# A change to a kernel

A Trainium2 kernel in raw Bass. Each change is traced through the code before it is run; then its result is given, and at the end why.

## The inputs

From the reference program:

~~~python
kernel_name = 'mk_pixart_resid_d4_seqx_r8_f18e18'
~~~

The reference program's inputs, by name, type and shape:

~~~text
x: float32 [4, 512, 128]
ctx_1024: float32 [4, 77, 128]
condB_pt: float32 [4]
condB_tau: float32 [4]
fside_BxS2_0: float32 [4, 77]
_lenS2: int32 [4]
L0_xcond_W_a: float32 [128, 128]
L0_xcond_W_c: float32 [128, 256]
L0_ffn_gw: float32 [128, 32]
L0_ffn_gb: float32 [32]
L0_ffn_w1: float32 [32, 128, 64]
L0_ffn_b1: float32 [32, 64]
L0_ffn_w3: float32 [32, 128, 64]
L0_ffn_b3: float32 [32, 64]
L0_ffn_w2: float32 [32, 64, 128]
L0_ffn_b2: float32 [32, 128]
L0_ffn_sw1: float32 [128, 128]
L0_ffn_sb1: float32 [128]
L0_ffn_sw3: float32 [128, 128]
L0_ffn_sb3: float32 [128]
L0_ffn_sw2: float32 [128, 128]
L0_ffn_sb2: float32 [128]
L1_xcond_Wq: float32 [128, 128]
L1_xcond_bq: float32 [128]
L1_xcond_Wk: float32 [128, 128]
L1_xcond_bk: float32 [128]
L1_xcond_Wv: float32 [128, 128]
L1_xcond_bv: float32 [128]
L1_xcond_Wo: float32 [128, 128]
L1_xcond_bo: float32 [128]
L1_ffn_router_w: float32 [8, 128]
L1_ffn_w1: float32 [8, 128, 512]
L1_ffn_w2: float32 [8, 512, 128]
L2_xcond_Wq: float32 [128, 128]
L2_xcond_bq: float32 [128]
L2_xcond_Wk: float32 [128, 128]
L2_xcond_bk: float32 [128]
L2_xcond_Wv: float32 [128, 128]
L2_xcond_bv: float32 [128]
L2_xcond_Wo: float32 [128, 128]
L2_xcond_bo: float32 [128]
L2_ffn_controller: float32 [128, 16, 4]
L2_ffn_f1: float32 [128, 16, 4, 64]
L2_ffn_f2: float32 [16, 4, 64, 128]
L2_ffn_bias: float32 [16, 4, 64]
L3_xcond_W_a: float32 [128, 128]
L3_xcond_W_c: float32 [128, 256]
L3_ffn_Wr: float32 [128, 8]
L3_ffn_br: float32 [8]
L3_ffn_ln_g: float32 [128]
L3_ffn_ln_b: float32 [128]
L3_ffn_W1: float32 [8, 128, 512]
L3_ffn_b1: float32 [8, 512]
L3_ffn_W2: float32 [8, 512, 128]
L3_ffn_b2: float32 [8, 128]
~~~

## The kernel

This version passes the check below. Parts that the changes do not touch are left out, as marked.

~~~python
import numpy as np
from contextlib import ExitStack
import concourse.bass as bass
from concourse import mybir
BATCH, SEQ, D, KEYS = 4, 512, 128, 77
P = 128
TPC = SEQ // P
NT = BATCH * TPC
E0, F0 = 32, 64
PAIRS = E0 // 2
E1, F1 = 8, 512
FC = F1 // P
HEADS, DK = 16, 8
ES, FS, GRP = 64, 64, 16
GPT = P // GRP
NG = NT * GPT
CHOICES = {1: 2, 3: 1}
SCATTERED = {1: 16 * TPC * CHOICES[1], 3: 16 * TPC * (CHOICES[1] + CHOICES[3])}
BLOCKS = {l: NT * k + E1 - 1 for l, k in CHOICES.items()}
GROUPS_OF_BLOCKS = {l: -(-b // 4) for l, b in BLOCKS.items()}
MAX_ROWS = 4 * max(GROUPS_OF_BLOCKS.values()) * P
# ... lines 22 to 27 stand in the diff
SMALL = [("ctxT", P, BK), ("pt", P, BATCH), ("tau", P, BATCH), ("delta", 1, BK)]
for _l in (0, 3):
    SMALL += [(f"waT{_l}", P, P), (f"wcT{_l}", P, 2 * P)]
for _l in (1, 2):
    SMALL += [(f"w{_n}T{_l}", P, P) for _n in "qkvo"]
    SMALL += [(f"b{_n}{_l}", P, 1) for _n in "qk"] + [(f"b{_n}{_l}", 1, P) for _n in "vo"]
SMALL += [("gw", P, E0), ("gb", 1, E0), ("b1_0", P, PAIRS), ("b3_0", P, PAIRS), ("b2_0", E0, P),
          ("sw1", P, P), ("sw3", P, P), ("sw2", P, P), ("sb1", P, 1), ("sb3", P, 1), ("sb2", P, 1),
          ("rwT", P, E1), ("ctrl", P, 2 * ES), ("bias2", P, ES // 2), ("wr", P, E1), ("br", 1, E1),
          ("b1_3", P, E1 * FC), ("lng", P, 1), ("lnb", P, 1)]
OFFSET, _at = {}, 0
for _n, _r, _c in SMALL:
    OFFSET[_n] = (_at, _r, _c)
    _at += _c
SMALL_COLS = _at
FIRST_COLS = OFFSET["waT3"][0]
WINDOW_ATT, GATED, HEADS_ATT, TOPK, CHOICE = range(5)
LAYERS = [(WINDOW_ATT, 0), (GATED, 0), (HEADS_ATT, 1), (TOPK, 1), (HEADS_ATT, 2), (CHOICE, 2),
          (WINDOW_ATT, 3), (TOPK, 3)]
CHOICE_AHEAD = 3
DVE_SCALED = {0, 4 * 3 + 2, 4 * 3 + 3, 4 * 4, 4 * 7, 4 * 7 + 1, 4 * 7 + 2, 4 * 7 + 3}
NORM_BUFFERS = 3
BUSY_LOAD, BUSY_NORM = 8, 9
VALUE_BANKS = {1: (5, 6, 2), 2: (0, 1, 2)}
TURN_AT, BACK_AT, GATES_AT = 2, 5, 12
ROUTE_AT, CHOOSE_STEPS = 4, 6
STEPS, BIAS_AT, SPREAD_RING = PAIRS + 1, 8, 8
A_BANKS, C_BANKS = (0, 1, 4), (2, 3, 5)
STRIPS, PER_STRIP = 4, HEADS // 4
PIECE = 103
PIECES = 3
KEYS_STRIP = PIECE * PIECES
ROUNDS = [[(0, 0), (1, 0), (2, 0)], [(3, 0), (0, 1), (1, 1)], [(2, 1), (3, 1), (0, 2)], [(1, 2), (2, 2), (3, 2)]]
SPLITS = 3
AUX = SPLITS * PER_STRIP + SPLITS
PREPS = [("KT", 1, 0), ("KT", 2, 0)] + [("aux", 0, c) for c in range(BATCH)]
PREP_AT = (0, 1, 8, 9, 10, 11)
VALUE_PREPS = {l: [("V", l, i) for i in range(PIECES)] for l in (1, 2)}
ROWS3 = BK + 4 * P + E1
def build(nc, x_in, small_in, lens_in, w13_in, w2_in, l1w1_in, l1w2_in, f1_in, f2_in, l3w1_in,
# ... lines 68 to 72 left out
    with ctx:
# ... lines 74 to 122 left out
        ones_b = sb("ones_b", [P, P], bf16)
# ... lines 124 to 220 left out
        gates_dram = [nc.dram_tensor(f"gates{c}", (E0, SEQ), f32).ap() for c in range(BATCH)]
# ... lines 222 to 225 left out
        BANKS = ctx.enter_context(nc.psum_tensor("banks", [P, 8, 512], f32))
        PS = [BANKS[:, i, :] for i in range(8)]
        bank_full = [sem(f"bank_full{i}") for i in range(8)]
        bank_free = [sem(f"bank_free{i}") for i in range(8)]
        SCORES_T, SCORES, SCORES_B, OUTS = "scoresT", "scores", "scoresB", "outs"
        GROUPS = {SCORES_T: (0, 1, 2), SCORES: (3, 4), SCORES_B: (0, 1), OUTS: (5, 6)}
        group_full = {g: sem(f"{g}_full") for g in GROUPS}
        group_free = {g: sem(f"{g}_free") for g in GROUPS}
        done_before = {1: 0, 3: BLOCKS[1] - GROUPS_OF_BLOCKS[1]}
        turn = {}
        fillings = {b: 0 for b in [*range(8), *GROUPS]}
        vacated = {}
        def claim(pe, bank, key):
            if bank in vacated:
                pe.wait_ge(*vacated[bank])
            fillings[bank] += 1
            vacated[bank] = (bank_free[bank], fillings[bank])
            turn[key] = (bank_full[bank], bank_free[bank], fillings[bank], PS[bank])
            return PS[bank]
        def claim_group(pe, group, key):
            for at in {vacated[b] for b in GROUPS[group] if b in vacated}:
                pe.wait_ge(*at)
            fillings[group] += 1
            for b in GROUPS[group]:
                vacated[b] = (group_free[group], fillings[group])
            turn[key] = (group_full[group], group_free[group], fillings[group], None)
        def full(eng, key):
            has, _, n, bank = turn[key]
            eng.wait_ge(has, n)
            return bank
        def drained(eng, key):
            _, left, n, _ = turn[key]
            eng.wait_ge(left, n)
        def chunk(c):
            return slice(c * SEQ, (c + 1) * SEQ)
        def tile_(t):
            return slice(t * P, (t + 1) * P)
        def normed_rows(n):
            return XR[:, n % BATCH] if layers[n // BATCH][0] in (TOPK, CHOICE) else XN[:, n % 2]
        def scaled_rows(n):
            return sem(f"ln_scaled{n // BATCH}"), TPC * (n % BATCH + 1)
        def group_of(c, k):
            return SCORES_B if c == 0 and k % 2 else SCORES
        block = ctx.enter_context(nc.Block())
        @block.tensor
# ... lines 271 to 278 stand in the diff
                last.then_inc(bank_full[7], 1)
            pe.wait_ge(sem("ident_ready"), 2)
            pe.wait_ge(sem("first_loaded"), 16)
            pe.wait_ge(sem("ones_ready"), 1)
            def window_prep(l, b):
                bank = claim(pe, b, ("Mk", l))
                mm(bank[:, 0:BK], small(f"waT{l}"), small("ctxT")).then_inc(bank_full[b], 1)
                bank = claim(pe, b + 1, ("Vw", l))
                for i in range(BATCH):
                    last = mm(bank[0:KEYS, tile_(i)], small("ctxT")[:, i * KEYS:(i + 1) * KEYS],
# ... lines 289 to 299 stand in the diff
                if what == "KT":
                    last = mm(bank[:, 0:BK], small(f"wkT{l}"), small("ctxT"))
                elif what == "V":
                    if l == 1 and i == 0:
                        pe.wait_ge(sem("ctx4_ready"), 1)
                        pe.wait_ge(sem("delta_ready"), 1)
                    bv = rows3[:, BK + (l + 1) * P:BK + (l + 2) * P]
                    mm(bank[0:PIECE, :].rearrange("p (c n) -> p c n", c=BATCH), ones_b[0:96, 0:PIECE],
                       bv.unsqueeze(1).to_broadcast([96, BATCH, P]), stop=False)
                    for c in range(BATCH):
                        last = mm(bank[0:PIECE, tile_(c)], ctx4[:, c, i * PIECE:(i + 1) * PIECE], small(f"wvT{l}"),
                                  start=False, stop=c == BATCH - 1)
                else:
                    if i == 0:
                        pe.wait_ge(sem("delta_ready"), 1)
                        pe.wait_ge(sem("masks_ready"), 1)
                    last = mm(bank[:, 0:PER_STRIP * KEYS], place3[:], rows3[:, i * KEYS:(i + 1) * KEYS].unsqueeze(1)
                              .to_broadcast([96, PER_STRIP, KEYS]))
                last.then_inc(bank_full[b], 1)
            def window_layer(s, l):
                def front(c):
                    n = 4 * s + c
                    if c or not s:
# ... lines 323 to 328 stand in the diff
                    for t in range(TPC):
                        last = mm(bank[:, t * KEYS:(t + 1) * KEYS], XNT[:, tile_(4 * c + t)],
                                  Mk[l][:, c * KEYS:(c + 1) * KEYS])
                    last.then_inc(bank_full[b], 1)
# ... lines 333 to 338 stand in the diff
                    last.then_inc(bank_full[b], 1)
# ... lines 340 to 345 stand in the diff
                    for t in range(TPC):
                        mm(bank[:, tile_(t)], eT[:, c % 2, tile_(t)], Vw[l][:, c, :], stop=False)
                        last = mm(bank[:, tile_(t)], XNT[:, tile_(4 * c + t)], small(f"wcT{l}")[:, P:2 * P],
                                  start=False)
                    last.then_inc(bank_full[b], 1)
                ahead = layers[s + 1:s + 2] == [(TOPK, 3)]
                logits, count = routing(s + 1, 3)
                gated_next = layers[s + 1:s + 2] == [(GATED, 0)]
                gate_logits, _ = gates(s + 1)
                front(0)
                if s == 0:
                    pe.wait_ge(sem("small_loaded"), 16)
                front(1)
                for i in range(1, BATCH + (3 if ahead else 1)):
                    c = i - 2
# ... lines 361 to 367 stand in the diff
                        logits(c)
# ... lines 369 to 375 stand in the diff
            def gates(s):
                def logits(c):
                    bank = claim(pe, 7, ("lg", s, c))
                    drained(pe, ("xt", 4 * s + c))
                    for t in range(TPC):
                        mm(bank[:, t * E0:(t + 1) * E0], XNT[:, tile_(4 * c + t)], small("gw"), stop=False)
                        last = mm(bank[:, t * E0:(t + 1) * E0], ones_row[:], small("gb"), start=False)
                    last.then_inc(bank_full[7], 1)
                def gatesT(c):
                    bank = claim(pe, 7, ("cwT", s, c))
                    pe.wait_ge(sem("cw_ready"), c + 1)
                    for t in range(TPC):
                        last = nc.tensor.transpose(bank[0:E0, tile_(t)], cw[:, c % 2, t, :], ident[:])
                    last.then_inc(bank_full[7], 1)
                return logits, gatesT
            def gated_back(c):
                bank = claim(pe, 7, ("ob", c))
                drained(pe, ("oT", c))
                for t in range(TPC):
                    last = nc.tensor.transpose(bank[:, tile_(t)], outT[:, tile_(t)], ident[:])
                last.then_inc(bank_full[7], 1)
            def gated_layer(s):
                logits, gatesT = gates(s)
                def up(c, k):
                    xc = XNT[:, chunk(c)]
                    i = k - 1
                    w1 = SLOT[0][:, i * P:(i + 1) * P] if k else small("sw1")
                    w3 = SLOT[0][:, 2048 + i * P:2048 + (i + 1) * P] if k else small("sw3")
                    r = (c * STEPS + k) % 3
                    mm(claim(pe, A_BANKS[r], ("A", c, k))[:], w1, xc).then_inc(bank_full[A_BANKS[r]], 1)
                    mm(claim(pe, C_BANKS[r], ("C", c, k))[:], w3, xc).then_inc(bank_full[C_BANKS[r]], 1)
                def down(c, k):
                    if k == 0:
                        claim(pe, 6, ("oT", c))
                        drained(pe, ("C", c, 0))
                    else:
                        pe.wait_ge(sem("h_ready"), c * PAIRS + k)
                    if c == 0 and k == 1:
                        pe.wait_ge(sem("w2_loaded"), 16)
                    w2 = SLOT[1][:, (k - 1) * P:k * P] if k else small("sw2")
                    last = mm(PS[6][:], w2, H1[:, (c * STEPS + k) % 2, :], start=k == 0, stop=k == PAIRS)
                    last.then_inc(sem("h_used"), 1) if k < PAIRS else last.then_inc(bank_full[6], 1)
                    if k == BIAS_AT:
                        drained(pe, ("cwT", s, c))
                        mm(PS[6][:], small("b2_0"), cwT[:, c % 2, :], start=False, stop=False)
                for c in range(BATCH):
                    for k in range(STEPS):
                        if c == 0 and k == 1:
                            gatesT(0)
                            pe.wait_ge(sem("w13_loaded"), 16)
                        up(c, k)
                        if k == BACK_AT and c:
                            gated_back(c - 1)
                        if c + 1 < BATCH:
                            if k == TURN_AT:
                                prep_xt(4 * s + c + 1)
                            if k == TURN_AT + 1:
                                logits(c + 1)
                            if k == GATES_AT:
                                gatesT(c + 1)
                        elif k == 12:
                            prep_xt(4 * (s + 1))
                        elif k == 13:
                            query(s + 1, layers[s + 1][1], 0)
                        if c + 1 == BATCH and k in PREP_AT:
                            heads_prep(PREPS[PREP_AT.index(k)])
                        if k:
                            down(c, k - 1)
                    down(c, PAIRS)
            def routing(s, l):
                w = CHOICES[l] * E1
                logits_bank, count_bank = (7, 7) if l == 1 else (6, 5)
                def logits(c):
                    n = 4 * s + c
                    if l == 1 and c == BATCH - 1:
                        prep_xt(n)
                    bank = claim(pe, logits_bank, ("rl", s, c))
                    if l == 3:
                        mm(bank[:, 0:TPC * E1].rearrange("p (t e) -> p t e", t=TPC), ones_b[0:96, :],
                           rows3[:, BK + 4 * P:ROWS3].unsqueeze(1).to_broadcast([96, TPC, E1]), stop=False)
                    drained(pe, ("xt", n))
                    for t in range(TPC):
                        last = mm(bank[:, t * E1:(t + 1) * E1], XNT[:, tile_(4 * c + t)],
                                  small("rwT" if l == 1 else "wr"), start=l == 1, stop=l == 1 or t == TPC - 1)
# ... lines 460 to 465 stand in the diff
                    for t in range(TPC):
                        one = ohb[:, t, 0:w]
                        if t + 1 < TPC:
                            mm(out_[:, t + 1:TPC, :], ones_b[:], one.unsqueeze(1).to_broadcast([P, TPC - 1 - t, w]),
                               start=False, stop=False, skip_group_check=True)
                        last = mm(bank[:, TPC * w:(TPC + 1) * w], ones_b[:], one, start=False,
                                  stop=t == TPC - 1, skip_group_check=True)
                    last.then_inc(bank_full[count_bank], 1)
                return logits, count
            def query(s, l, c):
                bank = claim(pe, 7, ("q", s, c))
                drained(pe, ("xt", 4 * s + c))
                mm(bank[:], small(f"wqT{l}"), XNT[:, chunk(c)]).then_inc(bank_full[7], 1)
            def strip(g, rows=32):
                return slice(32 * g, 32 * g + rows)
            def heads_layer(s, l):
                def scores(c, k):
                    group = group_of(c, k)
                    claim_group(pe, group, ("S", s, c, k))
                    b = GROUPS[group][0]
                    if k == 0:
                        drained(pe, ("q", s, c))
                        if c == 0:
                            pe.wait_ge(sem("kbd_ready"), 2)
                            drained(pe, PREPS[-1])
                    for i in range(2):
                        g = 2 * (k % 2) + i
                        mm(PS[b + i][:, 0:PER_STRIP * KEYS], onesm[strip(g, AUX), :],
                           auxw[strip(g, AUX), c, 0:PER_STRIP * KEYS], stop=False)
                    for i in range(2):
                        g = 2 * (k % 2) + i
                        last = mm(PS[b + i][:, 0:PER_STRIP * KEYS], qT[strip(g), c % 3, tile_(k // 2)],
                                  kbd[l][strip(g), c, 0:PER_STRIP * KEYS], start=False)
                    last.then_inc(group_full[group], 1)
                def maxT(c):
                    bank = claim(pe, 7, ("mT", s, c))
                    pe.wait_ge(sem(f"max_split{s}"), c + 1)
                    for t in range(TPC):
# ... lines 504 to 510 stand in the diff
                        piece = slice(p * PIECE, (p + 1) * PIECE)
                        mm(PS[i][0:PIECE, :], auxw[strip(g, AUX), c, piece], MT[strip(g, AUX), c % 2, :], stop=False)
                    for i, (g, p) in enumerate(ROUNDS[r]):
                        piece = slice(p * PIECE, (p + 1) * PIECE)
                        last = mm(PS[i][0:PIECE, :], kbd[l][strip(g), c, piece], qT[strip(g), c % 3, :], start=False)
                    last.then_inc(group_full[SCORES_T], 1)
                def values(c, r):
                    if r == 0:
                        claim_group(pe, OUTS, ("O", s, c))
                        if c == 0:
                            pe.wait_ge(sem("spread_ready"), 1)
                    drained(pe, ("ST", s, c, r))
                    k = (4 * c + r) % 2
                    for i, (g, p) in enumerate(ROUNDS[r]):
                        mm(PS[5][strip(g), :], vbd[l][:, p, c, 32 * g:32 * g + 32], PT[:, k, i, :],
                           start=p == 0, stop=p == PIECES - 1)
                    for q in range(TPC):
                        for i, (g, p) in enumerate(ROUNDS[r]):
                            last = mm(PS[6][strip(g), 0:P], ones_bd[:, p, q, :], PT[:, k, i, tile_(q)],
                                      start=p == 0 and q == 0, stop=p == PIECES - 1 and q == TPC - 1)
                    last.then_inc(sem(f"values_done{s}"), 1)
                def widen(c):
                    pe.wait_ge(sem(f"inv_ready{s}"), c + 1)
                    for q in range(TPC):
                        last = mm(PS[6][:, tile_(q)], spread[:, q, :], inv)
                    last.then_inc(sem(f"widened{s}"), 1)
                def project(c):
                    bank = claim(pe, 7, ("Y", s, c))
                    pe.wait_ge(sem(f"att_ready{s}"), c + 1)
                    bo = rows3[:, BK + (l - 1) * P:BK + l * P]
                    mm(bank.rearrange("p (t n) -> p t n", t=TPC), ones_b[0:96, :],
                       bo.unsqueeze(1).to_broadcast([96, TPC, P]), stop=False)
                    for t in range(TPC):
                        last = mm(bank[:, tile_(t)], attT[:, c % 2, tile_(t)], small(f"woT{l}"), start=False,
                                  stop=t == TPC - 1)
                    last.then_inc(bank_full[7], 1)
                ahead = layers[s + 1:s + 2] == [(TOPK, 1)]
                choice_next = layers[s + 1:s + 2] == [(CHOICE, 2)]
                logits, count = routing(s + 1, 1)
                after_gated = layers[s - 1][0] == GATED
                if after_gated:
                    scores(0, 0)
                    scores(0, 1)
                    gated_back(BATCH - 1)
                    scores(0, 2)
                    scores(0, 3)
                    prep_xt(4 * s + 1)
                    scores(0, 4)
                    scores(0, 5)
                    query(s, l, 1)
                    scores(0, 6)
                    scores(0, 7)
                    for key, b in zip(VALUE_PREPS[l][:2], VALUE_BANKS[l]):
                        heads_prep(key, b)
                    maxT(0)
                    heads_prep(VALUE_PREPS[l][2], VALUE_BANKS[l][2])
                else:
# ... lines 568 to 574 stand in the diff
                        window_prep(3, 5)
                    maxT(0)
                for c in range(BATCH):
                    more, after = c + 1 < BATCH, c + 2 < BATCH
                    turned = c and (ahead or choice_next and c <= CHOICE_AHEAD)
                    late = c == 0 and not after_gated
                    scoresT(c, 0)
                    if more and not late:
                        scores(c + 1, 0)
                    if c:
                        widen(c - 1)
                    if more and not late:
                        scores(c + 1, 1)
                    scoresT(c, 1)
                    if more and not late:
                        scores(c + 1, 2)
                    values(c, 0)
                    if c:
                        project(c - 1)
                    if more and not late:
                        scores(c + 1, 3)
                    if late:
                        prep_xt(4 * s + 1)
                    elif after:
                        prep_xt(4 * s + c + 2)
                    scoresT(c, 2)
                    if ahead and c >= 2:
                        count(c - 2)
# ... lines 603 to 608 stand in the diff
                    values(c, 1)
                    if late:
                        scores(c + 1, 2)
                        scores(c + 1, 3)
                    elif more:
                        scores(c + 1, 5)
                    if after and not late:
                        query(s, l, c + 2)
                    if more and not late:
                        scores(c + 1, 6)
                    scoresT(c, 3)
                    if late:
                        scores(c + 1, 4)
                        scores(c + 1, 5)
                    elif more:
                        scores(c + 1, 7)
                    values(c, 2)
                    if late:
                        scores(c + 1, 6)
# ... lines 628 to 634 stand in the diff
                        values(c, 3)
                        query(s, l, 2)
                    if more:
                        maxT(c + 1)
                    if not late:
                        values(c, 3)
                widen(BATCH - 1)
                if ahead:
                    count(BATCH - 2)
                project(BATCH - 1)
                if ahead:
                    for key, b in zip(VALUE_PREPS[2], VALUE_BANKS[2]):
                        heads_prep(key, b)
                    logits(BATCH - 1)
                    count(BATCH - 1)
            def topk_layer(s, l):
                def rows_in(g):
                    bank = claim(pe, 7, ("XB", s, g))
                    pe.wait_ge(sem(f"rows_loaded{s}_{g % 4}"), 16 * 4 * (g // 4 + 1))
                    for j in range(4):
                        last = nc.tensor.transpose(bank[:, tile_(j)], XB[:, g % 4, j, :], ident[:])
                    last.then_inc(bank_full[7], 1)
                def up(b):
                    bank = claim(pe, b % 4, ("HT", s, b))
                    if b % 4 == 0:
                        drained(pe, ("XB", s, b // 4))
                    pe.wait_ge(sem(f"up_copied{s}"), b + 1)
                    for f in range(FC):
                        last = mm(bank[:, tile_(f)], UPW[:, b % UP_RING, tile_(f)], XBT[:, b // 4 % 4, tile_(b % 4)])
                    last.then_inc(bank_full[b % 4], 1)
                def down(b):
                    k = 4 + b // 4 % 2
                    bank = claim(pe, k, ("Yd", s, b // 4)) if b % 4 == 0 else PS[k]
                    if l == 3:
                        pe.wait_ge(sem("relu_done"), FC * (b + 1))
                    else:
                        drained(pe, ("HT", s, b))
                    for f in range(FC):
                        last = mm(bank[:, tile_(b % 4)], HT[:, b % 4, tile_(f)],
                                  SLOT[3][:, bass.ds(columns[b] + f * P, P)], start=f == 0, stop=f == FC - 1)
# ... lines 675 to 684 stand in the diff
                        columns[b] = pe.value_load(offs[0:1, 0, b:b + 1], min_val=0, max_val=(E1 - 1) * F1)
                        up(b)
                    if b % 4 == 1 and b // 4 + 1 < GROUPS_OF_BLOCKS[l]:
                        rows_in(b // 4 + 1)
                    if b >= 2:
                        down(b - 2)
            def choice_layer(s):
                def front(c):
                    n = 4 * s + c
                    if c >= CHOICE_AHEAD:
                        prep_xt(n)
                    b = c % 2
                    bank = claim(pe, b, ("cl", c))
                    drained(pe, ("xt", n))
                    mm(bank[:], small("ctrl"), XNT[:, chunk(c)]).then_inc(bank_full[b], 1)
                def select(c):
                    bank = claim(pe, 2, ("pt", c))
                    pe.wait_ge(sem("perm_ready"), c + 1)
                    for t in range(TPC):
                        last = nc.tensor.transpose(bank[:, t * ES:(t + 1) * ES], PERM[0:ES, tile_(t)],
                                                   ident[0:ES, 0:ES])
                    last.then_inc(bank_full[2], 1)
                    for t in range(TPC):
                        b = 3 + t % 2
                        bank = claim(pe, b, ("sel", c, t))
                        if t < TPC - 1:
                            pe.wait_ge(sem("bd_ready"), c * (TPC - 1) + t + 1)
                        else:
                            drained(pe, ("pt", c))
                        mm(bank[:], XR[:, c, t, :], BD[:, t % 2, :, :].rearrange("p e g -> p (e g)"))\
                            .then_inc(bank_full[b], 1)
                front(0)
                for c in range(BATCH):
                    if c + 1 < BATCH:
                        front(c + 1)
                    select(c)
                pe.wait_ge(sem("f1_loaded"), 16)
# ... lines 722 to 724 left out
                def up(q):
                    b = q % 2
                    bank = claim(pe, b, ("cu", q))
                    for i in range(4):
                        for h in range(2):
                            e = 8 * q + 2 * i + h
                            last = mm(bank[h * FS:(h + 1) * FS, tile_(i)], SLOT[0][:, e * FS:(e + 1) * FS],
                                      SELT[:, e, :])
                    last.then_inc(bank_full[b], 1)
                def down(q):
# ... lines 735 to 737 left out
                    for i in range(4):
                        for h in range(2):
                            ins = mm(banks[h][:, tile_(i)],
# ... lines 741 to 744 left out
                for q in range(ES // 8):
                    up(q)
# ... lines 747 to 754 left out
                def rows(c, k):
# ... lines 756 to 762 left out
                def combine(c):
                    b = 2 + c % 2
                    bank = claim(pe, b, ("co", c))
                    pe.wait_ge(sem("pb_ready"), c + 1)
                    for k in range(4):
                        drained(pe, ("in", c, k))
                        for j in range(4):
                            last = mm(bank[32 * j:32 * j + 32, tile_(k)],
                                      XNT[:, c * SEQ + k * P + 32 * j:c * SEQ + k * P + 32 * j + 32],
                                      INTER[:, c % 2, k, tile_(j)])
                    last.then_inc(bank_full[b], 1)
                for c in range(BATCH):
                    for k in range(4):
                        rows(c, k)
                    if c:
                        combine(c - 1)
                if s + 1 < len(layers):
                    prep_xt(4 * (s + 1))
                combine(BATCH - 1)
            for s, (kind, l) in enumerate(layers):
                if kind == WINDOW_ATT:
                    window_layer(s, l)
                elif kind == GATED:
                    gated_layer(s)
                elif kind == HEADS_ATT:
                    heads_layer(s, l)
                elif kind == TOPK:
                    topk_layer(s, l)
                else:
                    choice_layer(s)
        @block.vector
        def _(dve):
            v = nc.vector
            counted = {}
            def mark(ins, name="dve_step"):
                ins.then_inc(sem(name), 1)
                counted[name] = counted.get(name, 0) + 1
                dve.wait_ge(sem(name), counted[name])
            def free(ins, key):
# ... lines 802 to 807 stand in the diff
                if step == 0:
# ... lines 809 to 815 stand in the diff
                    mark(v.tensor_copy(step128[:], step_i[:]))
                    mark(v.tensor_copy(bidx[:], bidx_i[:]))
                    mark(v.tensor_copy(desc[:], desc_i[:]))
                    mark(v.tensor_scalar(tie[:], tie_i[:], 1e-6 / (GRP - 1), None, ALU.mult))
                    mark(v.tensor_scalar(tau_s[:], small("tau"), float(DK) ** -0.5, None, ALU.mult))
            norm_order = []
            def ln_stats(n, src):
                k = len(norm_order)
                if k >= NORM_BUFFERS:
                    before = norm_order[k - NORM_BUFFERS]
                    dve.wait_ge(*scaled_rows(before))
                    if layers[before // BATCH] == (TOPK, 3):
                        dve.wait_ge(sem("ln_again"), TPC * (before % BATCH + 1))
                norm_order.append(n)
                a = k % NORM_BUFFERS
                for t in range(TPC):
                    ins = v.bn_stats(stats[:, t, :], src(t))
                    ins.then_inc(sem("bn_done"), 1)
                counted["bn"] = counted.get("bn", 0) + TPC
                dve.wait_ge(sem("bn_done"), counted["bn"])
                for t in range(TPC):
                    v.bn_aggr(mv[:, a, t, :], stats[:, t, :]).then_inc(sem("bn_done"), 1)
                counted["bn"] += TPC
                dve.wait_ge(sem("bn_done"), counted["bn"])
                mark(v.tensor_scalar(veps[:, a, :], mv[:, a, :, 1], 1e-5, None, ALU.add), "var_ready")
            def combine(s, l, c, part=None):
                nk = CHOICES[l]
                for j in range(TPC * nk * c, TPC * nk * (c + 1)) if part is None else (TPC * nk * c + part,):
                    t, k = divmod(j, nk)
                    dve.wait_ge(sem(f"gathered_{j % RING}"), 16 * (j // RING + 1 + (NT * CHOICES[1] // RING if l == 3 else 0)))
                    mark(v.scalar_tensor_tensor(X[:, t, :], YG[:, j % RING, :], GA[:, t, k:k + 1], X[:, t, :],
                                                ALU.mult, ALU.add), f"combined{s}")
            def scale_ln(n):
                c = n % BATCH
                counted["rstd"] = counted.get("rstd", 0) + 1
                dve.wait_ge(sem("rstd_ready"), counted["rstd"])
                a = norm_order.index(n) % NORM_BUFFERS
                for t in range(TPC):
# ... lines 854 to 938 left out
            def window_layer(s, l):
# ... lines 940 to 967 left out
                gate_route, gate_choose, split = gates(s + 1)
# ... lines 969 to 1002 left out
            def gates(s):
# ... lines 1004 to 1075 left out
            def gated_layer(s):
                route, choose, split = gates(s)
# ... lines 1078 to 1119 left out
            def routing(s, l):
# ... lines 1121 to 1160 left out
                def finish(c):
# ... lines 1162 to 1169 left out
                    rows = slotf[:, 4 * c:4 * c + 4, 0:nk]
                    tmp = s0[:, :, 0:w]
                    tmp_k = tmp.rearrange("p t (k e) -> p t k e", k=nk)
                    if nk == 2:
                        mark(v.scalar_tensor_tensor(tmp, POSA[:, 4 * c:4 * c + 4, :], float(CAPACITY), chosen,
                                                    ALU.is_le, ALU.mult))
                        mark(v.tensor_reduce(rows, tmp_k, AX, ALU.add))
                        mark(v.tensor_tensor(GA[:, 4 * c:4 * c + 4, :], GA[:, 4 * c:4 * c + 4, :], rows, ALU.mult))
# ... lines 1178 to 1182 left out
                    mark(v.tensor_reduce(rows, tmp_k, AX, ALU.add))
                    mark(v.tensor_copy(slots_in[:, 4 * c:4 * c + 4, 0:nk], rows), f"slots_in_ready{s}")
# ... lines 1185 to 1187 left out
            def heads_layer(s, l):
# ... lines 1189 to 1202 left out
                def inverse(c):
                    dve.wait_ge(sem(f"values_done{s}"), 4 * (c + 1))
                    mark(v.reciprocal(inv, PS[6][:, 0:P]), f"inv_ready{s}")
                def normed(c):
# ... lines 1207 to 1210 left out
                    mark(v.tensor_tensor(attT[:, c % 2, :], PS[6], attU, ALU.mult), f"att_ready{s}")
# ... lines 1212 to 1305 left out
            def topk_layer(s, l):
# ... lines 1307 to 1343 left out
                def relu(b):
# ... lines 1345 to 1357 left out
                    dve.sem_inc(turn[("HT", s, b)][1], 1)
                def result(n):
# ... lines 1360 to 1365 left out
                    v.tensor_tensor(YB[:, g % 2, tile_(n % 4)], turn[("Yd", s, g)][3][:, tile_(n % 4)],
                                    b2wide[:, bass.ds(column, D)], ALU.add).then_inc(sem("result_done"), 1)
                    if n % 4 == 3 or n == BLOCKS[l] - 1:
                        dve.wait_ge(sem("result_done"), n + 1)
                        dve.sem_inc(turn[("Yd", s, g)][1], 1)
# ... lines 1371 to 1475 left out
        def _(act):
            a = nc.scalar
            def free(ins, key):
                ins.then_inc(turn[key][1], 1)
            def prep_xt(n):
                bank = full(act, ("xt", n))
                free(a.activation(XNT[:, chunk(n % BATCH)], bank[:], ACT.Copy), ("xt", n))
            act.wait_ge(sem("dist_ready"), 1)
            a.activation(gauss[:], gauss[:], ACT.Exp, scale=-1.0 / DEV_POW).then_inc(sem("gauss_ready"), 1)
            def window_layer(s, l):
# ... lines 1486 to 1493 left out
                def back(c):
# ... lines 1495 to 1501 left out
                if not s:
                    prep_xt(0)
                prep_xt(4 * s + 1)
                exps(0)
                for i in range(1, BATCH + (2 if ahead else 1)):
# ... lines 1507 to 1509 left out
                    if ahead and 0 <= c < BATCH:
                        prep_xt(4 * (s + 1) + c)
                    if i + 1 < BATCH and not ahead:
                        prep_xt(4 * s + i + 1)
                    if gated_next and i == 2:
                        prep_xt(4 * (s + 1))
                    if i < BATCH:
                        exps(i)
                    if i - 1 < BATCH:
                        back(i - 1)
                    if i + 1 < BATCH and ahead:
                        prep_xt(4 * s + i + 1)
# ... lines 1522 to 1528 left out
            def gated_layer(s):
# ... lines 1530 to 1541 left out
                for c in range(BATCH):
                    for i in range(PAIRS + 1):
# ... lines 1544 to 1546 left out
                        if c + 1 < BATCH:
                            if i == TURN_AT:
                                prep_xt(4 * s + c + 1)
                            if i == ROUTE_AT:
                                gate_exps(s, c + 1)
                        elif i == 12:
                            prep_xt(4 * (s + 1))
                        elif i == 13:
                            query(s + 1, layers[s + 1][1], 0)
                leave(BATCH - 1)
            def query(s, l, c):
                bank = full(act, ("q", s, c))
                free(a.activation(qT[:, c % 3, :], bank[:], ACT.Identity, bias=small(f"bq{l}")), ("q", s, c))
            def heads_layer(s, l):
# ... lines 1561 to 1571 left out
                def numerators(c):
# ... lines 1573 to 1575 left out
                    a.activation(attU, PS[5], ACT.Copy).then_inc(sem(f"num_out{s}"), 1)
# ... lines 1577 to 1582 left out
                if after_gated:
                    prep_xt(4 * s + 1)
                    query(s, l, 1)
                else:
                    prep_xt(4 * s)
                    query(s, l, 0)
                maxT(0)
                for c in range(BATCH):
                    more, after = c + 1 < BATCH, c + 2 < BATCH
                    turned = c and (ahead or choice_next and c <= CHOICE_AHEAD)
                    late = c == 0 and not after_gated
# ... lines 1594 to 1597 left out
                    if late:
                        prep_xt(4 * s + 1)
                    elif after:
                        prep_xt(4 * s + c + 2)
                    exps(c, 2)
                    if late:
                        query(s, l, 1)
                    elif after:
                        query(s, l, c + 2)
                    exps(c, 3)
                    if late:
                        prep_xt(4 * s + 2)
                    if turned:
                        prep_xt(4 * (s + 1) + c - 1)
                    if ahead and c:
                        route_exps(s + 1, c - 1)
                    if late:
                        query(s, l, 2)
# ... lines 1616 to 1618 left out
                if ahead:
                    prep_xt(4 * (s + 1) + BATCH - 1)
# ... lines 1621 to 1674 left out
            def choice_layer(s):
# ... lines 1676 to 1683 left out
                for c in range(BATCH):
                    if CHOICE_AHEAD <= c + 1 < BATCH:
                        prep_xt(4 * s + c + 1)
# ... lines 1687 to 1715 left out
                if s + 1 < len(layers):
                    prep_xt(4 * (s + 1))
# ... lines 1718 to 1729 left out
        def _(pool):
            g = nc.gpsimd
            counted = [0]
            def mark(ins):
                ins.then_inc(sem("pool_step"), 1)
                counted[0] += 1
                pool.wait_ge(sem("pool_step"), counted[0])
# ... lines 1737 to 1772 left out
            g.affine_select(out=ident[:], in_=ident[:], compare_op=ALU.not_equal, fill=1.0, base=0,
# ... lines 1774 to 1778 left out
            for m, w, n in ((gmask, GRP, GPT),):
                mark(g.memset(m[:], 1.0))
                mark(g.affine_select(out=m[:], in_=m[:], compare_op=ALU.is_ge, fill=0.0, base=0,
                                     pattern=[[-w, n]], channel_multiplier=1))
                mark(g.affine_select(out=m[:], in_=m[:], compare_op=ALU.is_ge, fill=0.0, base=w - 1,
                                     pattern=[[w, n]], channel_multiplier=-1))
            mark(g.memset(tri[:], 1.0))
            mark(g.affine_select(out=tri[:], in_=tri[:], compare_op=ALU.is_ge, fill=0.0, base=0,
                                 pattern=[[1, P]], channel_multiplier=-1))
            mark(g.memset(lt8[:], 1.0))
            mark(g.affine_select(out=lt8[:], in_=lt8[:], compare_op=ALU.is_gt, fill=0.0, base=0,
# ... lines 1790 to 1797 left out
            mark(g.affine_select(out=piecemask[:], in_=piecemask[:], compare_op=ALU.is_ge, fill=0.0, base=0,
                                 pattern=[[PIECE, PIECES], [-KEYS, PER_STRIP]], channel_multiplier=1))
            g.affine_select(out=piecemask[:], in_=piecemask[:], compare_op=ALU.is_ge, fill=0.0, base=KEYS - 1,
# ... lines 1801 to 1896 left out
        def _(sp):
# ... lines 1898 to 1926 left out
            def move_rows(s, l):
# ... lines 1928 to 1931 left out
                def load(g):
# ... lines 1933 to 1944 left out
                for g in range(min(4, n_groups)):
                    load(g)
                for g in range(n_groups):
# ... lines 1948 to 1952 left out
                    if g + 4 < n_groups:
                        load(g + 4)
# ... lines 1955 to 1977 left out
def layout(a):
# ... lines 1979 to 2015 left out
    def up(w):
# ... lines 2017 to 2019 left out
    return {
# ... lines 2021 to 2023 left out
        "w13": np.concatenate([up(a["L0_ffn_w1"]), up(a["L0_ffn_w3"])], axis=1),
        "w2": down(a["L0_ffn_w2"]),
        "l1w1": up(a["L1_ffn_w1"]), "l1w2": down(a["L1_ffn_w2"]),
        "f1": a["L2_ffn_f1"].reshape(D, ES * FS), "f2": down(a["L2_ffn_f2"]),
        "l3w1": up(a["L3_ffn_W1"]), "l3w2": down(a["L3_ffn_W2"]),
# ... lines 2029 to 2041 left out
~~~

## The check

Each version is built for the chip and then run in the instruction-level simulator with its race detector on. The run must end, and the outputs must be finite and agree with the reference within bounds. A version can fail by a data race, a semaphore race, a deadlock, NaN or inf, wrong values, a read of memory that it has not written, or a refusal by the build. The simulator fills memory that was never written with NaN and refuses most reads of bytes that still belong to an earlier tile.

## Change 1, to the kernel above

~~~diff
--- before.py
+++ after.py
@@ -22,6 +22,9 @@
 REGION = NT * P
 RING = 8
 UP_RING = 3
+UNREAD = {"query": 3, "scores": 3, "first": 4, "second": 6, "late": 18, "norm": 5}
+FILL = {"scores": 3, "turn": 4, "first turn": 8, "back": 3, "norm": 4, "gated norm": 30, "gates": 6, "first up": 14,
+        "count": (10, 18, 14, 12), "rows": 30, "load": 16}
 CAPACITY = max(1, int(1.25 * BATCH * SEQ / E1 * 2))
 WINDOW, DEV_POW = 16.0, 128.0
 BK = BATCH * KEYS
@@ -271,8 +274,13 @@
         def _(pe):
             def mm(out_, lhsT, rhs, start=True, stop=True, **kw):
                 return nc.tensor.matmul(out_, lhsT, rhs, start=start, stop=stop, **kw)
-            def prep_xt(n):
+            def fill(bank, n):
+                for i in range(n):
+                    mm(bank.rearrange("p (t n) -> p t n", t=TPC), ones_b[:],
+                       ones_b[:].unsqueeze(1).to_broadcast([P, TPC, P]))
+            def prep_xt(n, unread=0):
                 bank = claim(pe, 7, ("xt", n))
+                fill(bank, unread)
                 pe.wait_ge(*scaled_rows(n))
                 for t in range(TPC):
                     last = nc.tensor.transpose(bank[:, tile_(t)], normed_rows(n)[:, t, :], ident[:])
@@ -289,11 +297,9 @@
                               small(f"wcT{l}")[:, 0:P])
                 last.then_inc(bank_full[b + 1], 1)
             window_prep(0, 0)
-            def busy(n):
-                pe.wait_ge(*vacated[7])
-                for i in range(n):
-                    mm(PS[7].rearrange("p (t n) -> p t n", t=TPC), ones_b[:],
-                       ones_b[:].unsqueeze(1).to_broadcast([P, TPC, P]))
+            def busy(n, b=7):
+                pe.wait_ge(*vacated[b])
+                fill(PS[b], n)
             def heads_prep(key, b=7):
                 what, l, i = key
                 bank = claim(pe, b, key)
@@ -323,6 +329,8 @@
                         prep_xt(n)
                     b = c % 2
                     bank = claim(pe, b, ("sc", s, c))
+                    if s or c:
+                        fill(bank, FILL["scores"])
                     if c == 0:
                         drained(pe, ("Mk", l))
                     drained(pe, ("xt", n))
@@ -333,6 +341,7 @@
                 def turn_back(c):
                     b = 2 + c % 2
                     bank = claim(pe, b, ("eT", s, c))
+                    fill(bank, FILL["turn" if s or c else "first turn"])
                     pe.wait_ge(sem(f"probs_ready{s}"), c + 1)
                     for t in range(TPC):
                         last = nc.tensor.transpose(bank[0:KEYS, tile_(t)], sc[:, c % 2, t, :], ident[:])
@@ -340,6 +349,7 @@
                 def back(c):
                     b = 4 if ahead else 4 + c % 2
                     bank = claim(pe, b, ("pre", s, c))
+                    fill(bank, FILL["back"])
                     if c == 0:
                         drained(pe, ("Vw", l))
                     drained(pe, ("eT", s, c))
@@ -361,7 +371,7 @@
                     if i - 1 < BATCH:
                         turn_back(i - 1)
                     if ahead and 0 <= c < BATCH:
-                        prep_xt(4 * (s + 1) + c)
+                        prep_xt(4 * (s + 1) + c, FILL["norm"])
                     if i - 1 < BATCH:
                         back(i - 1)
                     if ahead and 0 <= c < BATCH:
@@ -369,7 +379,7 @@
                     if i + 1 < BATCH:
                         front(i + 1)
                     if gated_next and i == 2:
-                        prep_xt(4 * (s + 1))
+                        prep_xt(4 * (s + 1), FILL["gated norm"])
                         gate_logits(0)
                     if ahead and 0 <= c < BATCH:
                         count(c)
@@ -460,6 +470,8 @@
                     last.then_inc(bank_full[logits_bank], 1)
                 def count(c):
                     bank = claim(pe, count_bank, ("cum", s, c))
+                    if l == 3:
+                        fill(bank, FILL["count"][c])
                     pe.wait_ge(sem(f"onehot_ready{s}"), c + 1)
                     out_ = bank[:, 0:TPC * w].rearrange("p (t n) -> p t n", t=TPC)
                     mm(out_, tri[:], ohb[:, :, 0:w], stop=False, skip_group_check=True)
@@ -504,7 +516,11 @@
                         last = nc.tensor.transpose(bank.bitcast(bf16)[:, tile_(t)], mxs[:, t, :], identb[:])
                     last.then_inc(bank_full[7], 1)
                 def scoresT(c, r):
+                    if c == 0 and r == 1:
+                        busy(UNREAD["second"], 5)
                     claim_group(pe, SCORES_T, ("ST", s, c, r))
+                    if c == 0 and r == 0:
+                        fill(PS[0], UNREAD["first"])
                     if r == 0:
                         drained(pe, ("mT", s, c))
                     for i, (g, p) in enumerate(ROUNDS[r]):
@@ -568,7 +584,9 @@
                     pe.wait_ge(sem(f"combined{s - 1}"), TPC * CHOICES[1])
                     busy(BUSY_NORM)
                     prep_xt(4 * s)
+                    busy(UNREAD["query"], 5)
                     query(s, l, 0)
+                    busy(UNREAD["scores"], 5)
                     for k in range(8):
                         scores(0, k)
                     if len(layers) > 6:
@@ -603,6 +621,7 @@
                     if late:
                         query(s, l, 1)
                         scores(c + 1, 0)
+                        busy(UNREAD["late"])
                         scores(c + 1, 1)
                     elif more:
                         scores(c + 1, 4)
@@ -628,7 +647,7 @@
                         prep_xt(4 * s + 2)
                         scores(c + 1, 7)
                     if turned:
-                        prep_xt(4 * (s + 1) + c - 1)
+                        prep_xt(4 * (s + 1) + c - 1, UNREAD["norm"])
                     if ahead and c:
                         logits(c - 1)
                     if late:
@@ -675,10 +694,12 @@
                     last.then_inc(bank_full[k], 1) if b % 4 == 3 or b == BLOCKS[l] - 1 \
                         else last.then_inc(sem("down_done"), 1)
                 pe.wait_ge(sem(f"down_loaded{l}"), 16)
+                if l == 3:
+                    busy(FILL["rows"])
                 pe.wait_ge(sem(f"offsets_ready{s}"), 1)
                 columns = {}
                 pe.wait_ge(sem(f"scattered_{BATCH - 1}"), SCATTERED[l])
-                busy(BUSY_LOAD)
+                busy(FILL["load"] if l == 3 else BUSY_LOAD)
                 rows_in(0)
                 for b in range(BLOCKS[l] + 2):
                     if b < BLOCKS[l]:
@@ -802,6 +823,7 @@
                 _, left, n, _ = turn[key]
                 ins.then_inc(left, 1)
                 dve.wait_ge(left, n)
+            mark(v.memset(ones_b[:], 1.0))
             mark(v.memset(ones_row[:], 1.0), "ones_ready")
             mark(v.memset(neghalf[:], -0.5), "neghalf_ready")
             def constants(step):
@@ -809,7 +831,6 @@
                     mark(v.memset(gs[:], -9.0))
                     mark(v.memset(me[:], -9.0))
                     mark(v.memset(r8[:], -9.0))
-                    mark(v.memset(ones_b[:], 1.0))
                     mark(v.memset(rows3[:], 0.0))
                 if step == 1:
                     mark(v.tensor_copy(region[:], region_i[:]))
~~~

### Trace

1. Hunks in order.
- Constants `UNREAD` and `FILL`: Python numbers only.
- `fill(bank, n)`: n matmuls of `ones_b` by `ones_b`, 512 fp32 columns, 128 partitions. `prep_xt` gains `unread`, filling bank 7.
- `busy(n, b=7)`: waits `vacated[b]`, fills `PS[b]`, makes no claim.
- Window layer: fills in `front` (banks 0, 1), `turn_back` (2, 3), `back` (4 or 4/5), and in two `prep_xt` calls (7).
- `count`: fill of bank 5 for l == 3.
- `scoresT`: `busy(6, 5)` at c=0, r=1; `fill(PS[0], 4)` at c=0, r=0.
- Heads layer: not after gated, two `busy(3, 5)` and, in the late branch, `busy(18)` on bank 7; when turned, `prep_xt(..., 5)`.
- TopK l=3: `busy(30)` before `offsets_ready`, and 16 in place of 8 afterwards.
- DVE: the `ones_b` memset moves ahead of `ones_ready`.

2. Operands of the new matmul. `ones_b` is bf16 [128,128]. The moving side broadcasts to [128, 4, 128] = 512 columns, and the output `bank.rearrange("p (t n) -> p t n", t=TPC)` is 512 fp32 = 2 KiB, exactly one bank. That is legal, and every result is the finite value 128. The keys used ("scores", "turn", "first turn", "back", "norm", "gated norm", "rows", "load", "count"; "query", "scores", "first", "second", "late", "norm") all exist. "gates" and "first up" are unused. `FILL["count"][c]` has four entries for c = 0..3.

3. Is `ones_b` written before its first read, now that fills begin in window layer 0? DVE issues `mark(v.memset(ones_b[:], 1.0))`, whose `mark` waits on `dve_step` 1, and only then issues the `ones_row` memset that increments `ones_ready`. PE has `pe.wait_ge(sem("ones_ready"), 1)` before `window_prep(0, 0)`. The first fill is in `turn_back(0)` or `front(1)`, both later on PE. The old memset in `constants(0)` is removed, so no second write races the reads. `mark` counts for itself, so the extra `dve_step` increment moves DVE's own waits consistently. No printed line of another engine waits on `dve_step`.

4. Can a fill overwrite bytes that another engine still reads? In `prep_xt`, `front`, `turn_back`, `back` and `count` the fill follows `claim`, which does `pe.wait_ge(*vacated[bank])`. Example: s=0, `front(1)` claims bank 1, which held ("Vw", 0), and waits `bank_free[1]` ≥ 1 before filling. `turn_back(0)` claims bank 2, which is absent from `vacated`, so it has no earlier user. A middle case: s=6, `front(0)` waits for the choice layer's bank 0 reader. The consumers wait for `bank_full`, incremented only by the last real matmul. The fill carries no increment, so no count shifts. The reader therefore cannot start on the fill, and no bank conflict arises here.

5. Do the real matmuls discard the 128s?
- `front`: every t starts with start=True.
- `back`: each 128-column tile starts with start=True, stop=False, then adds with start=False.
- `prep_xt` and `turn_back` are transposes, which overwrite.
- `count`, l=3, w=8: `mm(out_, tri[:], ...)` has start=True on columns 0..31. The total goes to columns 32..39 with start=False, where the fill set bits and left 128. The PSUM page of the Trainium skill says that a first matmul clears the bits over the whole 2 KiB bank on every quadrant it writes. `tri` gives 128 output partitions, so all four quadrants are cleared, and the first matmul into columns 32..39 overwrites. The 128s vanish.

6. `scoresT(0, 0)`: `claim_group` waits for the vacating of banks 0, 1, 2, then `fill(PS[0], 4)`. For s=4, banks 0 and 1 were SCORES_B with odd k, so the wait is its `group_free` at the latest filling, k=7. The first real write `mm(PS[i][0:PIECE, :], ..., stop=False)` starts with True. Its 103 partitions round to all four quadrants, so the later start=False matmul adds only to the aux product. MATMULs complete in program order, so the fill lands first.

7. `busy(n, 5)` makes no claim. Is bank 5 ever live at that point, and is `vacated[5]` defined?
- s=4, before and after `query(s, l, 0)`: the last claim of bank 5 was topk s=3. BLOCKS[1] = 16·2+7 = 39, groups 0..9, and group 9 (b=36..38) uses k = 4+9%2 = 5. ACT frees it in `results(9)`, with the `free` on its copy into `YB`. The wait needs no PE work that comes later.
- s=2, c=0, r=1: the last claim is ("V", 1, 0), since `VALUE_BANKS[1]` = (5, 6, 2). `scoresT(0, 0)` has already waited on bank 2, holding ("V", 1, 2). `values(0, 0)` would wait on bank 5 anyway.
- s=4, c=0, r=1: `window_prep(3, 5)` claimed bank 5 for ("Mk", 3), so the wait is for its copy.

8. Does this last case close a cycle? Previously ("Mk", 3) was awaited first at `values(0, 0)`, after `scoresT(0, 1)`; now it is awaited before that `scoresT`. A cycle would need the copy of Mk to sit behind `exps(0, 1)`, or behind work depending on it. ACT's printed order is `prep_xt`, `query`, `maxT(0)`, then the loop; the four lines 1594 to 1597 are left out, as is the DVE part. DVE's first visible dependence on the values is `inverse(0)`, needing `values_done` ≥ 4, and it already had to copy Mk before that since `values(0, 0)` waited for Mk. A copy between `exps(0, 1)` and `exps(0, 2)` on ACT cannot be excluded by a printed line, and nothing printed suggests it.

9. Is an accumulation in bank 5 open under `busy(6, 5)`? OUTS is claimed at `values(0, 0)`, and the loop has `scoresT(c, 1)` before `values(c, 0)`. c=0 only, so the previous OUTS user is absent in this layer. The later `claim_group(OUTS)` waits on the same `vacated[5]`, and PE order puts the fill before the start=True at p == 0.

10. `busy(18)` in the late branch, bank 7: the preceding claim is ("q", s, 1). `scores(c + 1, 0)` has `drained(pe, ("q", s, c))` at k=0 for c=1, immediately before, so the wait is already met. ACT reaches that query after `exps(0, 2)`, whose `scoresT(0, 2)` and PT slot release `values(0, 0)` were both issued earlier. No new blocking.

11. TopK s=7: `busy(30)` waits on `vacated[7]`. With s=6 the last bank 7 claim is ("xt", 31), since logits use 6 and counts 5. ACT frees it by `prep_xt(4 * (s + 1) + c)` at c=3. The second `busy(16)` uses the same tuple, and `rows_in(0)` claims after it. Writes are all PE, in order.

12. Turned `prep_xt(..., 5)` and the gated one with 30: the fill sits between `claim` and `wait_ge(*scaled_rows(n))`, adding no wait. Positions on ACT are unchanged, so bank 7's alternation holds.

13. Weighing. Every fill is behind a wait for the bank's last reader, carries no increment, and is erased by a start=True write on all quadrants. The riskiest new access is bank 5 at `scoresT(0, 1)`, closed by `pe.wait_ge(*vacated[b])` together with the later OUTS claim. The remaining doubt is the unseen position of the Mk copy, a possible deadlock. The count totals are closed by the zero region of `mm(out_, tri[:], ...)`. The forecast is a pass.

Verdict before the run: it passes the check (chance of passing: 90 in 100).

### Result

The version passed the check. It also gave the right result on a Trainium2 chip.

## Why change 1 passed

A near version read memory that it had not written, or went out of bounds:

~~~text
RuntimeError: Attempt to read data for sbuf tensor ones_b (id: 44) accessed memory that's uninitialized
~~~

From that version to this one:

~~~diff
--- before.py
+++ after.py
@@ -824,4 +824,5 @@
                 ins.then_inc(left, 1)
                 dve.wait_ge(left, n)
+            mark(v.memset(ones_b[:], 1.0))
             mark(v.memset(ones_row[:], 1.0), "ones_ready")
             mark(v.memset(neghalf[:], -0.5), "neghalf_ready")
@@ -831,5 +832,4 @@
                     mark(v.memset(me[:], -9.0))
                     mark(v.memset(r8[:], -9.0))
-                    mark(v.memset(ones_b[:], 1.0))
                     mark(v.memset(rows3[:], 0.0))
                 if step == 1:
~~~

The change makes PE read `ones_b` much earlier than before. `fill` now runs in window layer 0, first in `front(1)`, which PE issues before `turn_back(0)` and after `pe.wait_ge(sem("ones_ready"), 1)`.

What keeps this right is the order of two DVE lines. `mark(v.memset(ones_b[:], 1.0))` waits for its own `dve_step` increment, and only then does DVE issue the `ones_row` memset that raises `ones_ready`. Passing that wait therefore implies that `ones_b` is complete. The rule comes from the code and the message.

In the near version the memset sat in `constants(0)`, after `ones_ready`. That semaphore then said nothing about `ones_b`, and the run stopped with "sbuf tensor ones_b (id: 44) accessed memory that's uninitialized". The message does not name the reader; an early `fill` matmul is likely.

The bytes written by the fills are harmless. Each fill waits for the bank's last recorded reader, if there is one, and raises no semaphore. The real matmuls or transposes then overwrite the part of the bank that they produce; bytes outside it can keep 128. For `count` with l == 3, `mm(out_, tri[:], ...)` starts with `start=True` on 128 partitions. The skill's PSUM page says this clears the written bits of the whole bank on all four quadrants, so the `start=False` total in columns 32 to 39 overwrites the 128s.

The trace in hindsight. The forecast was right. Step 3 decided it: it tied the first read of `ones_b` to `ones_ready` through the wait inside `mark`, the very order that the near version lacked. Step 5 closed the stale 128s in `count`. Step 13 overstates one point: not every fill is erased on all quadrants. The transposes in `turn_back` write `bank[0:KEYS, tile_(t)]`, 77 partitions and so three quadrants, and `count` with l == 3 writes only columns 0 to 39, so some 128s stay outside the results. Step 8 left the place of the copy of ("Mk", 3) open because those lines are left out; the pass settles that the new wait on bank 5 closes no cycle in this program. Step 4's reader of bank 0 in the choice layer also rests partly on left-out lines, though `claim` waits for the last recorded user. Step 13 ranked bank 5 as the riskiest access, while the near run shows that the early read of `ones_b` was the one that broke.

To carry over. When filler matmuls are added early in a kernel, check that the semaphore which PE has already waited on is raised only after the memset of the filler's operand has completed. Check also that in each filled bank, on every quadrant, a real `start=True` matmul clears the written bits before any `start=False` matmul relies on them.
